# A change to a kernel

A Trainium2 kernel in raw Bass. Each change is traced through the code before it is run; then its result is given, and at the end why.

## The inputs

From the reference program:

~~~python
kernel_name = 'mk_xattn_ffn_d2_seqx_r8_62f09e'
~~~

The reference program's inputs, by name, type and shape:

~~~text
x: float32 [16, 128, 256]
ctx_2048: float32 [16, 128, 256]
L0_xattn_w: float32 [256]
L0_xattn_u: float32 [256]
L0_ffn_gate_w: float32 [16, 256]
L0_ffn_w13: float32 [16, 352, 256]
L0_ffn_w2: float32 [16, 256, 176]
L0_ffn_sw13: float32 [704, 256]
L0_ffn_sw2: float32 [256, 352]
L1_ffn_weight: float32 [256, 256]
L1_ffn_scale: float32 [256]
~~~

## The kernel

This version passes the check below. Parts that the changes do not touch are left out, as marked.

~~~python
from contextlib import ExitStack
import concourse.bass as bass
from concourse import mybir
# ... lines 4 to 10 stand in the diff
P = 128
BATCH, POS, FEAT = 16, 128, 256
HALF = FEAT // P
BB = 4
BLOCKS = BATCH // BB
TOK = BB * POS
EXPERTS, INNER, TOP_K = 16, 176, 6
SHARED = 2 * INNER
TILES = -(-(EXPERTS * INNER + SHARED) // P)
HEADS = 8
CH = POS // HEADS
PAIRS = HEADS // 2
STACK = 6 * CH
LN_EPS = 1e-5
# ... lines 25 to 31 stand in the diff
ROUTE_SCALE = H_SCALE * 0.5 / (W_SCALE * W_SCALE)
SLOTS = 3 * TILES
WKV_START = 23 - SLOTS
WKV_HALF = 13
# ... lines 36 to 41 stand in the diff
def attn_start(m):
    return SLOTS * (m // BB + 1) + 5 + ATTN_GAP * (m % BB)
def attn_steps(slot):
# ... lines 45 to 50 stand in the diff
        for m, a in attn_steps(slot):
            if 6 <= a < 14:
                score[("max", m, a - 6)] = len(score) + 1
            if a == 14:
# ... lines 55 to 62 stand in the diff
                misc[("ffn", m)] = len(misc) + 1
        for n, w in wkv_steps(slot):
            for h in range(HALF):
# ... lines 66 to 69 left out
                if w == 33 + 2 * h:
                    misc[("x2", n, h)] = len(misc) + 1
            if w == 38:
                misc[("gate", n)] = len(misc) + 1
# ... lines 74 to 81 stand in the diff
        def sb(name, shape, dt=F32):
            return ctx.enter_context(nc.sbuf_tensor(name, shape, dt))
        def bank(name):
            return ctx.enter_context(nc.psum_tensor(name, [P, 512], F32))
# ... lines 86 to 90 left out
        gw_hi = sb("gw_hi", [P, HALF, EXPERTS], F16)
        gw_lo = sb("gw_lo", [P, HALF, EXPERTS], F16)
        arena = sb("arena", [P, 9 * FEAT])
        stage = [arena[:, 3 * FEAT * i:3 * FEAT * (i + 1)] for i in range(3)]
# ... lines 95 to 104 stand in the diff
        neg_half = sb("neg_half", [P, BB])
        pos_half = sb("pos_half", [P, 1])
        res = [sb(f"res{i}", [P, BB, FEAT]) for i in range(3)]
# ... lines 108 to 125 left out
        ex = sb("ex", [P, BB, EXPERTS])
        small = sb("small", [P, 4, BB])
        probs = sb("probs", [P, BB, EXPERTS + 2])
# ... lines 129 to 136 stand in the diff
        t1 = sb("t1", [P, TOK])
        hb = [sb(f"hb{i}", [P, TOK]) for i in range(2)]
        h_hi = [sb(f"h_hi{i}", [P, TOK], F16) for i in range(2)]
        h_lo = [sb(f"h_lo{i}", [P, TOK], F16) for i in range(2)]
# ... lines 141 to 144 left out
        q = sb("q", [P, FEAT])
        q_hi = sb("q_hi", [P, FEAT], F32R)
# ... lines 147 to 158 stand in the diff
        rstd4 = sb("rstd4", [P, 1])
        x4n = sb("x4n", [P, FEAT])
# ... lines 161 to 170 stand in the diff
        consts_in = sem("consts_in")
        consts_set = sem("consts_set")
# ... lines 173 to 176 left out
        var_ready = sem("var_ready")
        rstd_ready = sem("rstd_ready")
# ... lines 179 to 183 left out
        vs_ready = sem("vs_ready")
        yk_ready = sem("yk_ready")
# ... lines 186 to 192 stand in the diff
        w2_lo_ready = sem("w2_lo_ready")
# ... lines 194 to 201 stand in the diff
        h_lo_ready = sem("h_lo_ready")
        y_done = sem("y_done")
# ... lines 204 to 210 left out
        q_lo_ready = sem("q_lo_ready")
        kraw_in = sem("kraw_in")
# ... lines 213 to 219 stand in the diff
        qz_in1 = sem("qz_in1")
# ... lines 221 to 230 stand in the diff
        misc_written = sem("misc_written")
        misc_read = sem("misc_read")
# ... lines 233 to 237 left out
        stored = sem("stored")
        stage_in = [sem(f"stage_in{i}") for i in range(3)]
# ... lines 240 to 249 stand in the diff
            def load_const(dst, src):
                sp.dma_start(dst, src).then_inc(consts_in, 16)
# ... lines 252 to 260 stand in the diff
                if n >= 3:
                    sp.wait_ge(x_in, 16 * (n - 2))
                if n >= 1:
                    sp.wait_ge(v_in, 32 * n)
                    sp.wait_ge(vs_ready, 4 * n)
# ... lines 266 to 276 stand in the diff
                    if j >= 3:
                        sp.wait_ge(w13_hi_ready, j - 2)
                        sp.wait_ge(w13_lo_ready, j - 2)
                        sp.wait_ge(w2_lo_ready, j - 2)
                        sp.wait_ge(stage_in[j % 3], 16 * (j // 3))
                    sp.dma_start(stage[j % 3], experts[j]).then_inc(stage_in[j % 3], 16)
            def attention(m, a):
                i = m % 2
# ... lines 285 to 291 stand in the diff
                        sp.wait_ge(w2_lo_ready, TILES)
                        for i in range(3):
                            sp.wait_ge(stage_in[i], 16 * len(range(i, TILES, 3)))
                    sp.dma_start(kraw, ctx_heads[m]).then_inc(kraw_in, 16)
                    sp.dma_start(vb, ctx_feat[m].rearrange("(h p) t -> p h t", p=P)).then_inc(vb_in, 16)
                if a == 2:
                    sp.wait_ge(q_hi_ready, m + 1)
                    if m >= 2:
                        sp.wait_ge(qz_in[i], 96 * (m // 2))
                    sp.dma_start(q_scratch[i, 0], q_hi[:, :].bitcast(F32)).then_inc(q_out[i], 16)
# ... lines 302 to 311 left out
                if a == 15:
                    sp.wait_ge(misc_read, misc_no[("shift", m)])
                    if m >= 2:
                        sp.wait_ge(shift_in, 32 * (m - 1))
                    sp.dma_start(m_scratch[i], shift[:, :].bitcast(F32)).then_inc(shift_out, 16)
                    sp.wait_ge(shift_out, 16 * (m + 1))
                    for half in range(2):
                        sp.dma_start(qz[i][STACK + half:STACK + half + 1, :, half * FEAT:(half + 1) * FEAT].bitcast(F32),
                                     m_scratch[i:i + 1, half * PAIRS:(half + 1) * PAIRS, :]).then_inc(shift_in, 16)
                if a == ATTN_LAST:
                    sp.wait_ge(res_ready, m + 1)
# ... lines 323 to 328 stand in the diff
                    wkv(n, w)
            sp.wait_ge(stored, 16 * BATCH)
        @block.gpsimd
        def _(pool):
            nc.gpsimd.memset(neg_half[:, :], -0.5).then_inc(consts_set, 1)
            nc.gpsimd.memset(pos_half[:, :], 0.5).then_inc(consts_set, 1)
            nc.gpsimd.memset(top[:, :, 0:1], NEG).then_inc(consts_set, 1)
# ... lines 336 to 353 stand in the diff
            def moe(slot):
                t, r = slot // 3, slot % 3
                if r == 2 and 0 <= t < TILES * BLOCKS:
                    pool.wait_ge(h_hi_ready, t + 1)
                    nc.gpsimd.tensor_tensor(h_lo[t % 2][:, :], hb[t % 2][:, :], h_hi[t % 2][:, :],
                                            ALU.subtract).then_inc(h_lo_ready, 1)
            def weights(slot):
                if slot % 3 == 0 and 0 <= slot // 3 + 3 < TILES:
# ... lines 362 to 364 left out
                    nc.gpsimd.tensor_tensor(w2_lo[:, j, :], stage[j % 3][:, 2 * FEAT:3 * FEAT], w2_hi[:, j, :],
                                            ALU.subtract).then_inc(w2_lo_ready, 1)
            def attention(m, a):
# ... lines 368 to 370 left out
                if a == 1:
                    pool.wait_ge(q_hi_ready, m + 1)
                    if m >= 1:
# ... lines 374 to 386 stand in the diff
                    pool.wait_ge(square_ready, m + 1)
                    nc.gpsimd.tensor_tensor(sc[:, 1:2], sc[:, 0:1], pos_half[:, :], ALU.pow).then_inc(norm_ready, 1)
            def wkv(n, w):
                if w == 0:
                    norm_scale(var_ready, 2 * n + 1, rstd[:, :], ve[:, :], BB, rstd_ready)
                if w == 30:
                    norm_scale(var_ready, 2 * n + 2, rstd[:, :], ve[:, :], BB, rstd_ready)
                for h in range(HALF):
                    c = 2 * n + h
                    if w == 7 + WKV_HALF * h:
                        pool.wait_ge(top_ready, c + 1)
                        nc.gpsimd.tensor_tensor(keep[:, :, :], top[:, :, 0:POS], top[:, :, 1:POS + 1],
                                                ALU.subtract).then_inc(gaps_ready, 1)
                        nc.gpsimd.tensor_tensor(take[:, :, :], kT[h][:, :, :], top[:, :, 1:POS + 1],
                                                ALU.subtract).then_inc(gaps_ready, 1)
                    if w == 9 + WKV_HALF * h:
                        if c == 0:
                            pool.wait_ge(v_in, 32)
                        elif h == 0:
                            pool.wait_ge(v_in, 32 * (n + 1))
                        pool.wait_ge(exps_ready, 3 * c + 3)
                        nc.gpsimd.tensor_tensor(take_v[:, :, :], take[:, :, :], vT[:, h, :, :], ALU.mult).then_inc(vs_ready, 1)
                        nc.gpsimd.tensor_tensor(now_v[:, :, :], now[:, :, :], vT[:, h, :, :], ALU.mult).then_inc(vs_ready, 1)
# ... lines 410 to 417 left out
        def _(act):
            def moe(slot):
# ... lines 420 to 432 left out
                if 0 <= n < BLOCKS and slot % SLOTS == 2:
# ... lines 434 to 436 left out
                    for c in range(HALF):
                        nc.scalar.activation(ysb[:, c, :], y_ps[c][:, :], ACT.Copy,
                                             scale=1.0 / (H_SCALE * W_SCALE)).then_inc(y_copied, 1)
# ... lines 440 to 447 left out
            def attention(m, a):
# ... lines 449 to 454 left out
                if a == 2:
                    act.wait_ge(kraw_in, 16 * (m + 1))
                    if m >= 2:
                        act.wait_ge(score_written, score_no[("exp", m - 2, 7)])
                    nc.scalar.activation(ks[i][0:STACK, :, :], kraw, ACT.Copy).then_inc(ks_hi_ready, 1)
                if a == 14:
                    act.wait_ge(misc_written, misc_no[("shift", m)])
                    if m >= 1:
                        act.wait_ge(shift_out, 16 * m)
                    nc.scalar.activation(shift[:, :], misc_ps[0:HEADS, 0:FEAT], ACT.Copy, scale=-1.0).then_inc(misc_read, 1)
                if 18 <= a < 26:
                    e = a - 18
# ... lines 467 to 480 stand in the diff
                                         ACT.Copy).then_inc(misc_read, 1)
# ... lines 482 to 484 left out
            def wkv(n, w):
                for h in range(HALF):
                    c = 2 * n + h
                    if w == 3 + h:
                        act.wait_ge(misc_written, misc_no[("k", n, h)])
                        nc.scalar.activation(kT[h][:, :, :], misc_ps[:, :].rearrange("p (b t) -> p b t", b=BB),
                                             ACT.Copy).then_inc(misc_read, 1)
                    if w == 8 + WKV_HALF * h:
                        if c == 0:
                            act.wait_ge(early_in, 16 * N_EARLY)
                        act.wait_ge(gaps_ready, 2 * c + 2)
                        nc.scalar.activation(keep[:, :, :], keep[:, :, :], ACT.Exp, bias=wu[:, h, 0:1]).then_inc(exps_ready, 1)
                        nc.scalar.activation(take[:, :, :], take[:, :, :], ACT.Exp).then_inc(exps_ready, 1)
                        act.wait_ge(own_ready, c + 1)
                        nc.scalar.activation(now[:, :, :], now[:, :, :], ACT.Exp).then_inc(exps_ready, 1)
                    if w == 33 + 2 * h:
                        if n >= 2:
                            act.wait_ge(up_ready, TILES * (n - 1))
                        act.wait_ge(misc_written, misc_no[("x2", n, h)])
                        nc.scalar.activation(xT_hi[n % 2][:, h, :], misc_ps[:, :], ACT.Copy).then_inc(x2_hi_ready, 1)
                if w == 38:
                    act.wait_ge(misc_read, misc_no[("gate", n)])
# ... lines 507 to 513 stand in the diff
                moe(slot)
# ... lines 515 to 520 left out
        def _(dve):
            steps = [0]
            def link(ins):
                steps[0] += 1
                ins.then_inc(dve_step, 1)
                dve.wait_ge(dve_step, steps[0])
            def norm_stats(xs, st, mean_var, var_eps, var_ready):
# ... lines 528 to 533 left out
                nc.vector.tensor_scalar(var_eps[0], var_eps[1], LN_EPS, None, ALU.add).then_inc(var_ready, 1)
            def moe(slot):
                t, r = slot // 3, slot % 3
                if 0 <= t < TILES * BLOCKS:
                    if r == 0:
                        dve.wait_ge(tanh_ready, t + 1)
# ... lines 540 to 553 stand in the diff
                    for c in range(2):
                        part = res[n % 3][:, 2 * c:2 * c + 2, :]
                        ins = nc.vector.tensor_tensor(part, part, y_ps[c][:, :].rearrange("p (b f) -> p b f", b=2), ALU.add)
# ... lines 557 to 569 left out
            def attention(m, a):
                xb = res[(m // BB) % 3][:, m % BB, :]
                if a == 0:
                    norm_stats([xb], [stats3[:, :]], [mv3[:, :]], (ve3[:, :], mv3[:, 1:2]), var3_ready)
                if a == 1:
# ... lines 575 to 577 left out
                    nc.vector.tensor_scalar(q[:, :], xb, mv3[:, 0:1], rstd3[:, 0:1], ALU.subtract, ALU.mult).then_inc(q_ready, 1)
                if a == 3:
                    dve.wait_ge(ks_hi_ready, m + 1)
                    low = ks[m % 2][64:STACK, :, :]
                    nc.vector.tensor_tensor(low, kraw[64:STACK, :, :], low.bitcast(F32), ALU.subtract).then_inc(ks_ready, 1)
                if 6 <= a < 14:
                    v = a - 6
                    p, tt = v // 2, v % 2
# ... lines 586 to 603 stand in the diff
                    dve.wait_ge(rstd4_ready, m + 1)
                    nc.vector.tensor_scalar(x4n[:, :], xb, mv4[:, 0:1], rstd4[:, 0:1], ALU.subtract, ALU.mult).then_inc(x4_ready, 1)
                if a == 33:
                    dve.wait_ge(misc_written, misc_no[("ffn", m)])
                    if m == 0:
                        dve.wait_ge(consts_in, 16 * N_CONSTS)
                    nc.vector.tensor_tensor(fo[:, :], misc_ps[:, 0:FEAT], ffn_s[:, :], ALU.mult).then_inc(misc_read, 1)
                    dve.wait_ge(misc_read, misc_no[("ffn", m)])
# ... lines 612 to 638 left out
            def wkv(n, w):
# ... lines 640 to 711 left out
                if w == 41:
                    for b in range(BB):
                        ins = nc.vector.max(top8[:, b, :], probs[:, b, :])
                    link(ins)
                    for b in range(BB):
# ... lines 717 to 737 stand in the diff
            nc.vector.scalar_tensor_tensor(gw_lo[:, :, :], gw[:, :, :], W_SCALE, gw_hi[:, :, :], ALU.mult,
                                           ALU.subtract).then_inc(gate_w_lo, 1)
            for slot in range(FIRST_SLOT, LAST_SLOT + 1):
# ... lines 741 to 744 left out
                for n, w in wkv_steps(slot):
                    wkv(n, w)
        @block.tensor
        def _(pe):
            def misc_free(key):
# ... lines 750 to 757 stand in the diff
                    for wt, xt in ((w13_hi, xT_hi), (w13_lo, xT_hi), (w13_hi, xT_lo)):
                        last = k == HALF - 1 and xt is xT_lo
# ... lines 760 to 762 left out
            def down(t):
# ... lines 764 to 769 left out
                for c in range(HALF):
                    cols = slice(c * P, (c + 1) * P)
# ... lines 772 to 776 left out
            def moe(slot):
                t, r = slot // 3, slot % 3
                n, j = t // TILES, t % TILES
                if 0 <= t < TILES * BLOCKS:
                    if r == 0:
                        if j == 0:
                            pe.wait_ge(misc_read, misc_no[("x2", n, 1)])
                        if n == 0:
                            pe.wait_ge(w13_lo_ready, j + 1)
                        if t >= 1:
# ... lines 787 to 798 stand in the diff
                if r == 2 and 0 <= t - 1 < TILES * BLOCKS:
                    down(t - 1)
                b = slot // SLOTS - 1
                if 0 <= b < BLOCKS and slot % SLOTS == 4:
                    pe.wait_ge(y_copied, 2 * (b + 1))
                    for bb in range(BB):
                        for c in range(HALF):
                            col = (bb % 2) * FEAT + c * P
                            ins = nc.tensor.transpose(y_ps[bb // 2][:, col:col + P], ysb[:, c, bb * P:(bb + 1) * P], eye_sb[:, :])
                    ins.then_inc(y_turned, 1)
            def attention(m, a):
                i = m % 2
                if 6 <= a < 14:
                    v = a - 6
                    p, tt = v // 2, v % 2
                    if v == 0:
                        pe.wait_ge(qz_in[i], 96 * (m // 2 + 1))
                        pe.wait_ge(ks_ready, m + 1)
# ... lines 817 to 828 stand in the diff
                if 18 <= a < 26:
                    e = a - 18
                    p, st = e // 2, e % 2
# ... lines 832 to 855 stand in the diff
                    for h in range(HALF):
                        ins = nc.tensor.transpose(misc_ps[:, h * P:(h + 1) * P], x4n[:, h * P:(h + 1) * P], eye_sb[:, :])
                    ins.then_inc(misc_written, 1)
                if a == 33:
                    misc_free(("ffn", m))
                    pe.wait_ge(misc_read, misc_no[("x4", m)])
                    for h in range(HALF):
                        ins = nc.tensor.matmul(misc_ps[:, 0:FEAT], x4T[:, h, :], ffn_sb[:, h, :], start=(h == 0), stop=(h == HALF - 1))
                    ins.then_inc(misc_written, 1)
            def wkv(n, w):
                for h in range(HALF):
                    if w == 3 + h:
                        misc_free(("k", n, h))
                        pe.wait_ge(xn_ready, 2 * n + 1)
                        for b in range(BB):
                            ins = nc.tensor.transpose(misc_ps[:, b * P:(b + 1) * P], xn[:, b, h * P:(h + 1) * P], eye_sb[:, :])
                        ins.then_inc(misc_written, 1)
                    if w == 16 + WKV_HALF * h:
                        misc_free(("y", n, h))
                        pe.wait_ge(yk_ready, 2 * n + h + 1)
                        for b in range(BB):
                            ins = nc.tensor.transpose(misc_ps[:, b * P:(b + 1) * P], yk[:, b, :], eye_sb[:, :])
                        ins.then_inc(misc_written, 1)
                    if w == 33 + 2 * h:
                        misc_free(("x2", n, h))
                        pe.wait_ge(xn_ready, 2 * n + 2)
                        for b in range(BB):
                            ins = nc.tensor.transpose(misc_ps[:, b * P:(b + 1) * P], xn[:, b, h * P:(h + 1) * P], eye_sb[:, :])
                        ins.then_inc(misc_written, 1)
                if w == 38:
                    misc_free(("gate", n))
                    pe.wait_ge(gate_w_lo, 1)
                    i = n % 2
                    for b in range(BB):
                        for k in range(HALF):
                            tok = slice(b * P, (b + 1) * P)
                            for xt, wt in ((xT_hi, gw_hi), (xT_lo, gw_hi), (xT_hi, gw_lo)):
                                ins = nc.tensor.matmul(misc_ps[:, b * EXPERTS:(b + 1) * EXPERTS], xt[i][:, k, tok], wt[:, k, :],
                                                       start=(k == 0 and xt is xT_hi and wt is gw_hi),
                                                       stop=(k == HALF - 1 and wt is gw_lo))
# ... lines 896 to 904 stand in the diff
            pe.wait_ge(consts_set, N_SET)
            for slot in range(FIRST_SLOT, LAST_SLOT + 1):
                moe(slot)
                for m, a in attn_steps(slot):
# ... lines 909 to 930 stand in the diff
    import concourse.bacc as bacc
    from concourse.bass_utils import run_bass_kernel_spmd
# ... lines 933 to 937 left out
    ctx_heads = np.concatenate([a, a, b, b, a, b], axis=1)
# ... lines 939 to 946 left out
    experts = np.concatenate([gate.reshape(TILES, P, FEAT), up.reshape(TILES, P, FEAT), w2], axis=2)
    arrays = {
        "x": x,
        "ctx_feat": c.transpose(0, 2, 1),
        "ctx_heads": ctx_heads,
        "experts": experts,
        "gate_w": arr(L0_ffn_gate_w).T.reshape(HALF, P, EXPERTS).transpose(1, 0, 2),
# ... lines 954 to 963 stand in the diff
    args = [nc.dram_tensor(name, v.shape, mybir.dt.from_np(v.dtype), kind="ExternalInput").ap() for name, v in arrays.items()]
    out = nc.dram_tensor("out", (BATCH, POS, FEAT), F32, kind="ExternalOutput").ap()
    build(nc, *args, out)
    r = run_bass_kernel_spmd(nc, [arrays], core_ids=[0])
    return r.results[0]["out"]
~~~

## The check

Each version is built for the chip and then run in the instruction-level simulator with its race detector on. The run must end, and the outputs must be finite and agree with the reference within bounds. A version can fail by a data race, a semaphore race, a deadlock, NaN or inf, wrong values, a read of memory that it has not written, or a refusal by the build. The simulator fills memory that was never written with NaN and refuses most reads of bytes that still belong to an earlier tile.

## Change 1, to the kernel above

~~~diff
--- before.py
+++ after.py
@@ -4,7 +4,6 @@
 F32 = mybir.dt.float32
 F32R = mybir.dt.float32r
 F16 = mybir.dt.float16
-BF16 = mybir.dt.bfloat16
 ALU = mybir.AluOpType
 ACT = mybir.ActivationFunctionType
 AX_X = mybir.AxisListType.X
@@ -25,7 +24,6 @@
 BALL_EPS = 1e-7
 MAX_NORM = 0.99
 NEG = -1e38
-BF16_ONE = 0x3F80
 CLAMP = 60.0
 W_SCALE = 64.0
 H_SCALE = 8.0
@@ -36,6 +34,7 @@
 ATTN_GAP = 18
 FIRST_SLOT = WKV_START
 ATTN_LAST = 38
+ROUTED = EXPERTS * INNER // P
 LAST_SLOT = SLOTS * BLOCKS + 5 + ATTN_GAP * (BB - 1) + ATTN_LAST
 def wkv_start(n):
     return WKV_START + SLOTS * n
@@ -45,6 +44,21 @@
     return [(m, slot - attn_start(m)) for m in range(BATCH) if 0 <= slot - attn_start(m) <= ATTN_LAST]
 def wkv_steps(slot):
     return [(n, slot - wkv_start(n)) for n in range(BLOCKS) if 0 <= slot - wkv_start(n) < SLOTS]
+def route_parts():
+    parts, landed, had = [], [], [0, 0, 0]
+    for r in range(ROUTED * BLOCKS):
+        j = r % ROUTED
+        cuts = []
+        row = j * P
+        while row < (j + 1) * P:
+            e = row // INNER
+            end = min((e + 1) * INNER, (j + 1) * P)
+            cuts.append((e, row - j * P, end - j * P))
+            row = end
+        had[r % 3] += len(cuts)
+        parts.append(cuts)
+        landed.append(16 * had[r % 3])
+    return parts, landed
 def bank_uses():
     misc, score = {}, {}
     for slot in range(FIRST_SLOT, LAST_SLOT + 1):
@@ -55,8 +69,8 @@
                 misc[("shift", m)] = len(misc) + 1
             if 18 <= a < 26:
                 score[("exp", m, a - 18)] = len(score) + 1
-            if a == 28:
-                misc[("sums", m)] = len(misc) + 1
+            if a == 29:
+                misc[("att", m)] = len(misc) + 1
             if a == 32:
                 misc[("x4", m)] = len(misc) + 1
             if a == 33:
@@ -74,8 +88,11 @@
             if w == 46:
                 misc[("route", n)] = len(misc) + 1
     return misc, score
-def build(nc, x, ctx_feat, ctx_heads, experts, gate_w, decay_bonus, ffn_w, ffn_scale, rows_of, sums_of, eye, eye_b, out):
+def build(nc, x, ctx_feat, ctx_heads, experts, gate_w, decay_bonus, ffn_w, ffn_scale, eye, out):
     misc_no, score_no = bank_uses()
+    score_of = {no: key for key, no in score_no.items()}
+    parts, parts_in = route_parts()
+    c_scratch = nc.dram_tensor("c_scratch", (2, EXPERTS, TOK), F32, kind="Internal").ap()
     q_scratch = nc.dram_tensor("q_scratch", (2, 2, P, FEAT), F32, kind="Internal").ap()
     m_scratch = nc.dram_tensor("m_scratch", (2, HEADS, FEAT), F32, kind="Internal").ap()
     with ExitStack() as ctx:
@@ -95,10 +112,7 @@
         ysb = arena[:, 0:HALF * TOK].rearrange("p (h t) -> p h t", h=HALF)
         kraw = arena[0:STACK, 4 * FEAT:8 * FEAT].rearrange("p (a k) -> p a k", a=PAIRS)
         vb = arena[:, 8 * FEAT:9 * FEAT].rearrange("p (h t) -> p h t", h=HALF)
-        rows_sb = sb("rows_sb", [96, TILES * P], BF16)
-        sums_sb = sb("sums_sb", [P, P])
         eye_sb = sb("eye_sb", [P, P])
-        eye_b_sb = sb("eye_b_sb", [P, P], BF16)
         wu = sb("wu", [P, HALF, 2])
         ffn_sb = sb("ffn_sb", [P, HALF, FEAT])
         ffn_s = sb("ffn_s", [P, FEAT])
@@ -129,8 +143,8 @@
         top8 = sb("top8", [P, BB, 8])
         rest = sb("rest", [P, BB, EXPERTS + 2])
         route = sb("route", [P, BB, EXPERTS])
-        route3 = sb("route3", [P, BB, 96], BF16)
-        cT = [sb(f"cT{i}", [96, TOK], BF16) for i in range(2)]
+        cT = sb("cT", [EXPERTS, TOK])
+        cb = [sb(f"cb{i}", [P, TOK]) for i in range(3)]
         xT_hi = [sb(f"xT_hi{i}", [P, HALF, TOK], F16) for i in range(2)]
         xT_lo = [sb(f"xT_lo{i}", [P, HALF, TOK], F16) for i in range(2)]
         th = sb("th", [P, TOK])
@@ -147,12 +161,15 @@
         q_lo = sb("q_lo", [P, FEAT], F32R)
         qz = [sb(f"qz{i}", [P, PAIRS, 2 * FEAT], F32R) for i in range(2)]
         ks = [sb(f"ks{i}", [P, PAIRS, FEAT], F32R) for i in range(2)]
-        vz = sb("vz", [P, HALF, HEADS * (P + CH)])
+        v_hi = sb("v_hi", [P, HALF, HEADS, CH + 1], F16)
+        v_lo = sb("v_lo", [P, HALF, HEADS, CH + 1], F16)
         mx = sb("mx", [P, HALF, HEADS])
         shift = sb("shift", [HEADS, FEAT], F32R)
         pr = [sb(f"pr{i}", [P, 2 * FEAT]) for i in range(2)]
-        sums = sb("sums", [P, FEAT])
-        rsum = sb("rsum", [P, FEAT])
+        pr_hi = [sb(f"pr_hi{i}", [P, 2 * FEAT], F16) for i in range(2)]
+        pr_lo = [sb(f"pr_lo{i}", [P, 2 * FEAT], F16) for i in range(2)]
+        rsum = sb("rsum", [P, HALF * HEADS])
+        att = sb("att", [P, HALF, POS])
         stats4 = sb("stats4", [P, 6])
         mv4 = sb("mv4", [P, 2])
         ve4 = sb("ve4", [P, 1])
@@ -161,10 +178,11 @@
         x4T = sb("x4T", [P, HALF, POS])
         fo = sb("fo", [P, FEAT])
         sc = sb("sc", [P, 12])
-        gate_ps, up_ps, route_ps = bank("gate_ps"), bank("up_ps"), bank("route_ps")
+        gate_ps, up_ps = bank("gate_ps"), bank("up_ps")
         y_ps = [bank("y_ps0"), bank("y_ps1")]
-        score_ps, av_ps, misc_ps = bank("score_ps"), bank("av_ps"), bank("misc_ps")
-        misc_b = misc_ps[:, :].bitcast(BF16)
+        score_ps = [bank("score_ps0"), bank("score_ps1")]
+        av_ps, misc_ps = bank("av_ps"), bank("misc_ps")
+        av = av_ps[:, 0:HALF * HEADS * (CH + 1)].rearrange("p (g c) -> p g c", c=CH + 1)
         def sem(name):
             return ctx.enter_context(nc.semaphore(name))
         early_in = sem("early_in")
@@ -186,7 +204,6 @@
         x2_hi_ready = sem("x2_hi_ready")
         dve_step = sem("dve_step")
         logits_exp = sem("logits_exp")
-        split_ready = sem("split_ready")
         w13_hi_ready = sem("w13_hi_ready")
         w13_lo_ready = sem("w13_lo_ready")
         w2_hi_ready = sem("w2_hi_ready")
@@ -194,8 +211,16 @@
         gate_ready = sem("gate_ready")
         tanh_ready = sem("tanh_ready")
         gate_used = sem("gate_used")
-        route_ready = sem("route_ready")
         route_used = sem("route_used")
+        route_set = sem("route_set")
+        route_out = sem("route_out")
+        route_in = [sem(f"route_in{i}") for i in range(3)]
+        max_read = sem("max_read")
+        exp_read = sem("exp_read")
+        pr_hi_ready = sem("pr_hi_ready")
+        pr_lo_ready = sem("pr_lo_ready")
+        v_hi_ready = sem("v_hi_ready")
+        att_ready = sem("att_ready")
         up_ready = sem("up_ready")
         h_ready = sem("h_ready")
         h_hi_ready = sem("h_hi_ready")
@@ -213,7 +238,7 @@
         ks_hi_ready = sem("ks_hi_ready")
         ks_ready = sem("ks_ready")
         vb_in = sem("vb_in")
-        vz_ready = sem("vz_ready")
+        v_ready = sem("v_ready")
         q_out0 = sem("q_out0")
         q_out1 = sem("q_out1")
         qz_in0 = sem("qz_in0")
@@ -221,10 +246,7 @@
         shift_out = sem("shift_out")
         shift_in = sem("shift_in")
         score_written = sem("score_written")
-        score_read = sem("score_read")
         av_done = sem("av_done")
-        sums_set = sem("sums_set")
-        av_read = sem("av_read")
         var4_ready = sem("var4_ready")
         rstd4_ready = sem("rstd4_ready")
         x4_ready = sem("x4_ready")
@@ -240,10 +262,8 @@
         q_out = [q_out0, q_out1]
         qz_in = [qz_in0, qz_in1]
         N_EARLY = 3
-        N_CONSTS = 5
-        N_SET = 16
-        def heads_view(flat, st, h):
-            return flat[:, st, h * P:(h + 1) * P]
+        N_CONSTS = 2
+        N_SET = 12
         block = ctx.enter_context(nc.Block())
         @block.sync
         def _(sp):
@@ -252,9 +272,7 @@
             sp.dma_start(wu[:, :, :], decay_bonus).then_inc(early_in, 16)
             sp.dma_start(eye_sb[:, :], eye).then_inc(early_in, 16)
             sp.dma_start(gw[:, :, :], gate_w).then_inc(early_in, 16)
-            def wkv(n, w):
-                if w != 0:
-                    return
+            def load(n):
                 if n >= 3:
                     sp.wait_ge(stored, 16 * BB * (n - 2))
                 sp.dma_start(res[n % 3][:, :, :], x[BB * n:BB * n + BB].rearrange("b t c -> t b c")).then_inc(x_in, 16)
@@ -266,11 +284,32 @@
                 for h in range(HALF):
                     sp.dma_start(vT[:, h, :, :], ctx_feat[BB * n:BB * n + BB, h * P:(h + 1) * P, :].rearrange("b p t -> p b t")).then_inc(v_in, 16)
                 if n == 0:
-                    load_const(eye_b_sb[:, :], eye_b.bitcast(BF16))
-                    load_const(rows_sb[:, :], rows_of.bitcast(BF16))
-                    load_const(sums_sb[:, :], sums_of)
                     load_const(ffn_sb[:, :, :], ffn_w)
                     load_const(ffn_s[:, :], ffn_scale.partition_broadcast(P))
+            def wkv(n, w):
+                if w == 0:
+                    load(n)
+                if w == 47:
+                    sp.wait_ge(misc_read, misc_no[("route", n)])
+                    if n >= 1:
+                        sp.wait_ge(route_out, 16 * n)
+                    if n >= 2:
+                        for i in range(3):
+                            last = max(r for r in range(ROUTED * (n - 1)) if r % 3 == i)
+                            sp.wait_ge(route_in[i], parts_in[last])
+                    sp.dma_start(c_scratch[n % 2], cT[:, :]).then_inc(route_out, 16)
+            def route(slot):
+                t = (slot + 3) // 3
+                n, j = t // TILES, t % TILES
+                if slot % 3 == 0 and 0 <= t < TILES * BLOCKS and j < ROUTED:
+                    r = ROUTED * n + j
+                    if j == 0:
+                        sp.wait_ge(route_out, 16 * (n + 1))
+                    if r >= 3:
+                        sp.wait_ge(route_used, r - 2)
+                        sp.wait_ge(route_in[r % 3], parts_in[r - 3])
+                    for e, a, b in parts[r]:
+                        sp.dma_start(cb[r % 3][a:b, :], c_scratch[n % 2, e].partition_broadcast(b - a)).then_inc(route_in[r % 3], 16)
             def weights(slot):
                 if slot % 3 == 0 and 0 <= slot // 3 + 5 < TILES:
                     j = slot // 3 + 5
@@ -285,7 +324,7 @@
                 if a == 0:
                     if m >= 1:
                         sp.wait_ge(ks_ready, m)
-                        sp.wait_ge(vz_ready, m)
+                        sp.wait_ge(v_ready, m)
                         sp.wait_ge(kraw_in, 16 * m)
                         sp.wait_ge(vb_in, 16 * m)
                     else:
@@ -323,6 +362,7 @@
                     sp.dma_start(out[m], res[(m // BB) % 3][:, m % BB, :]).then_inc(stored, 16)
             for slot in range(FIRST_SLOT, LAST_SLOT + 1):
                 weights(slot)
+                route(slot)
                 for m, a in attn_steps(slot):
                     attention(m, a)
                 for n, w in wkv_steps(slot):
@@ -336,18 +376,11 @@
             nc.gpsimd.memset(num_s[:, :, 0:1], 0.0).then_inc(consts_set, 1)
             nc.gpsimd.memset(den_s[:, :, 0:1], 0.0).then_inc(consts_set, 1)
             nc.gpsimd.memset(probs[:, :, EXPERTS:EXPERTS + 2], 3.0).then_inc(consts_set, 1)
-            nc.gpsimd.memset(route3[:, :, :], 0.0).then_inc(consts_set, 1)
-            nc.gpsimd.memset(sums[:, :], 0.0).then_inc(consts_set, 1)
-            nc.gpsimd.memset(vz[:, :, :], 0.0).then_inc(consts_set, 1)
+            nc.gpsimd.memset(v_hi[:, :, :, CH:CH + 1], 1.0).then_inc(consts_set, 1)
+            nc.gpsimd.memset(v_lo[:, :, :, CH:CH + 1], 0.0).then_inc(consts_set, 1)
             for i in range(2):
                 nc.gpsimd.memset(qz[i][:, :, :].bitcast(F32), 0.0).then_inc(consts_set, 1)
-            pool.wait_ge(consts_set, 13)
-            nc.gpsimd.memset(route3[:, :, EXPERTS:EXPERTS + 1], ROUTE_SCALE).then_inc(consts_set, 1)
-            for h in range(HEADS):
-                col = h * P + (96 + h if h < PAIRS else h - PAIRS)
-                ins = nc.gpsimd.memset(vz[:, :, col:col + 1], 1.0)
-                if h >= HEADS - 2:
-                    ins.then_inc(consts_set, 1)
+            pool.wait_ge(consts_set, N_SET)
             def norm_scale(var_ready, no, dst, src, width, rstd_ready):
                 pool.wait_ge(var_ready, no)
                 nc.gpsimd.tensor_tensor(dst, src, neg_half[:, 0:width], ALU.pow).then_inc(rstd_ready, 1)
@@ -374,13 +407,18 @@
                         pool.wait_ge(q_out[(m - 1) % 2], 32 * ((m - 1) // 2 + 1))
                     nc.gpsimd.tensor_tensor(q_lo[:, :], q[:, :], q_hi[:, :].bitcast(F32), ALU.subtract).then_inc(q_lo_ready, 1)
                 if a == 10:
-                    pool.wait_ge(vb_in, 16 * (m + 1))
-                    if m >= 1:
-                        pool.wait_ge(av_done, 8 * m)
+                    pool.wait_ge(v_hi_ready, 2 * (m + 1))
                     for st in range(HALF):
-                        dst = vz[:, st, :].rearrange("p (h c) -> p h c", h=HEADS)[:, :, 0:CH]
-                        ins = nc.gpsimd.tensor_copy(dst, vb[:, st, :].rearrange("p (h c) -> p h c", h=HEADS))
-                    ins.then_inc(vz_ready, 1)
+                        ins = nc.gpsimd.tensor_tensor(v_lo[:, st, :, 0:CH], vb[:, st, :].rearrange("p (h c) -> p h c", h=HEADS),
+                                                      v_hi[:, st, :, 0:CH], ALU.subtract)
+                    ins.then_inc(v_ready, 1)
+                if 19 <= a < 27:
+                    e = a - 19
+                    pool.wait_ge(pr_hi_ready, 8 * m + e + 1)
+                    if 8 * m + e >= 2:
+                        pool.wait_ge(av_done, 8 * m + e - 1)
+                    nc.gpsimd.tensor_tensor(pr_lo[e % 2][:, :], pr[e % 2][:, :], pr_hi[e % 2][:, :],
+                                            ALU.subtract).then_inc(pr_lo_ready, 1)
                 if a == 30:
                     norm_scale(var4_ready, m + 1, rstd4[:, :], ve4[:, :], 1, rstd4_ready)
                 if a == 35:
@@ -467,14 +505,19 @@
                     no = score_no[("exp", m, e)]
                     act.wait_ge(score_written, no)
                     if 8 * m + e >= 2:
+                        act.wait_ge(pr_lo_ready, 8 * m + e - 1)
+                    nc.scalar.activation(pr[e % 2][:, :], score_ps[no % 2][:, :], ACT.Exp, scale=1.0 / CH).then_inc(exp_read, 1)
+                    act.wait_ge(exp_read, 8 * m + e + 1)
+                    if 8 * m + e >= 2:
                         act.wait_ge(av_done, 8 * m + e - 1)
-                    nc.scalar.activation(pr[e % 2][:, :], score_ps[:, :], ACT.Exp, scale=1.0 / CH).then_inc(score_read, 1)
-                if a == 27:
-                    act.wait_ge(av_done, 8 * (m + 1))
-                    if m == 0:
-                        act.wait_ge(consts_set, N_SET)
-                    nc.scalar.activation(sums[96:96 + PAIRS, :], av_ps[96:96 + PAIRS, 0:FEAT], ACT.Copy).then_inc(sums_set, 1)
-                    nc.scalar.activation(sums[0:PAIRS, :], av_ps[0:PAIRS, FEAT:2 * FEAT], ACT.Copy).then_inc(sums_set, 1)
+                    nc.scalar.activation(pr_hi[e % 2][:, :], pr[e % 2][:, :], ACT.Copy).then_inc(pr_hi_ready, 1)
+                if a == 10:
+                    act.wait_ge(vb_in, 16 * (m + 1))
+                    if m >= 1:
+                        act.wait_ge(av_done, 8 * m)
+                    for st in range(HALF):
+                        nc.scalar.activation(v_hi[:, st, :, 0:CH], vb[:, st, :].rearrange("p (h c) -> p h c", h=HEADS),
+                                             ACT.Copy).then_inc(v_hi_ready, 1)
                 if a == 32:
                     act.wait_ge(misc_written, misc_no[("x4", m)])
                     nc.scalar.activation(x4T[:, :, :], misc_ps[:, 0:FEAT].rearrange("p (h t) -> p h t", h=HALF),
@@ -507,7 +550,9 @@
                     nc.scalar.activation(ex[:, :, :], lg[:, :, :], ACT.Exp, scale=1.0 / W_SCALE).then_inc(logits_exp, 1)
                 if w == 46:
                     act.wait_ge(misc_written, misc_no[("route", n)])
-                    nc.scalar.activation(cT[n % 2][:, :], misc_b[0:96, 0:TOK], ACT.Copy).then_inc(misc_read, 1)
+                    if n >= 1:
+                        act.wait_ge(route_out, 16 * n)
+                    nc.scalar.activation(cT[:, :], misc_ps[0:EXPERTS, :], ACT.Copy).then_inc(misc_read, 1)
             act.wait_ge(early_in, 16 * N_EARLY)
             nc.scalar.activation(gw_hi[:, :, :], gw[:, :, :], ACT.Copy, scale=W_SCALE).then_inc(gate_w_hi, 1)
             for slot in range(FIRST_SLOT, LAST_SLOT + 1):
@@ -540,14 +585,21 @@
                         nc.vector.scalar_tensor_tensor(t1[:, :], th[:, :], 1.0, gate_ps[:, :], ALU.add,
                                                        ALU.mult).then_inc(gate_used, 1)
                     if r == 1:
+                        j = t % TILES
                         dve.wait_ge(gate_used, t + 1)
-                        dve.wait_ge(route_ready, t + 1)
-                        nc.vector.tensor_tensor(t1[:, :], t1[:, :], route_ps[:, :], ALU.mult).then_inc(route_used, 1)
-                        dve.wait_ge(route_used, t + 1)
+                        if j < ROUTED:
+                            c = ROUTED * (t // TILES) + j
+                            dve.wait_ge(route_in[c % 3], parts_in[c])
+                            nc.vector.tensor_tensor(t1[:, :], t1[:, :], cb[c % 3][:, :], ALU.mult).then_inc(route_used, 1)
+                            dve.wait_ge(route_used, c + 1)
                         dve.wait_ge(up_ready, t + 1)
                         if t >= 2:
                             dve.wait_ge(h_lo_ready, t - 1)
-                        nc.vector.tensor_tensor(hb[t % 2][:, :], t1[:, :], up_ps[:, :], ALU.mult).then_inc(h_ready, 1)
+                        if j < ROUTED:
+                            nc.vector.tensor_tensor(hb[t % 2][:, :], t1[:, :], up_ps[:, :], ALU.mult).then_inc(h_ready, 1)
+                        else:
+                            nc.vector.scalar_tensor_tensor(hb[t % 2][:, :], t1[:, :], ROUTE_SCALE, up_ps[:, :], ALU.mult,
+                                                           ALU.mult).then_inc(h_ready, 1)
                 n = slot // SLOTS - 1
                 if 0 <= n < BLOCKS and slot % SLOTS == 4:
                     dve.wait_ge(y_turned, n + 1)
@@ -586,18 +638,19 @@
                     no = score_no[("max", m, v)]
                     dve.wait_ge(score_written, no)
                     dst = mx[:, tt, :].rearrange("q (a p) -> q a p", a=2)[:, :, p]
-                    nc.vector.tensor_reduce(dst, score_ps[:, :].rearrange("q (a k) -> q a k", a=2), AX_X,
-                                            ALU.max).then_inc(score_read, 1)
+                    nc.vector.tensor_reduce(dst, score_ps[no % 2][:, :].rearrange("q (a k) -> q a k", a=2), AX_X,
+                                            ALU.max).then_inc(max_read, 1)
                 if a == 28:
-                    dve.wait_ge(misc_written, misc_no[("sums", m)])
-                    nc.vector.reciprocal(rsum[:, :], misc_ps[:, 0:FEAT]).then_inc(misc_read, 1)
-                    dve.wait_ge(misc_read, misc_no[("sums", m)])
+                    dve.wait_ge(av_done, 8 * (m + 1))
+                    link(nc.vector.reciprocal(rsum[:, :], av[:, :, CH]))
+                    if m >= 1:
+                        dve.wait_ge(misc_written, misc_no[("att", m - 1)])
+                    nc.vector.tensor_tensor(att[:, :, :].rearrange("p t (h c) -> p (t h) c", h=HEADS), av[:, :, 0:CH],
+                                            rsum[:, :].unsqueeze(2).to_broadcast([P, HALF * HEADS, CH]), ALU.mult).then_inc(att_ready, 1)
                 if a == 29:
-                    x_lo, x_hi = res[(m // BB) % 3][0:64, m % BB, :], res[(m // BB) % 3][64:P, m % BB, :]
-                    nc.vector.tensor_tensor(rsum[0:64, :], rsum[0:64, :], av_ps[0:64, 0:FEAT], ALU.mult)
-                    nc.vector.tensor_tensor(rsum[64:P, :], rsum[64:P, :], av_ps[64:P, FEAT:2 * FEAT], ALU.mult).then_inc(av_read, 1)
-                    dve.wait_ge(av_read, m + 1)
-                    link(nc.vector.tensor_tensor(xb, xb, rsum[:, :], ALU.add))
+                    dve.wait_ge(misc_written, misc_no[("att", m)])
+                    nc.vector.tensor_tensor(xb, xb, misc_ps[:, 0:FEAT], ALU.add).then_inc(misc_read, 1)
+                    dve.wait_ge(misc_read, misc_no[("att", m)])
                 if a == 30:
                     norm_stats([xb], [stats4[:, :]], [mv4[:, :]], (ve4[:, :], mv4[:, 1:2]), var4_ready)
                 if a == 31:
@@ -717,21 +770,15 @@
                         ins = nc.vector.match_replace(rest[:, b, :], top8[:, b, :], probs[:, b, :], 0.0)
                     link(ins)
                 if w == 42:
+                    if n >= 1:
+                        dve.wait_ge(misc_written, misc_no[("route", n - 1)])
                     link(nc.vector.tensor_tensor(route[:, :, :], probs[:, :, 0:EXPERTS], rest[:, :, 0:EXPERTS], ALU.subtract))
                     link(nc.vector.tensor_reduce(small[:, 2, :], route[:, :, :], AX_X, ALU.add))
                     link(nc.vector.tensor_scalar(small[:, 2, :], small[:, 2, :], 1e-20, None, ALU.add))
                     link(nc.vector.reciprocal(small[:, 3, :], small[:, 2, :]))
                     link(nc.vector.tensor_scalar(small[:, 3, :], small[:, 3, :], ROUTE_SCALE, None, ALU.mult))
-                    link(nc.vector.tensor_tensor(route[:, :, :], route[:, :, :],
-                                                 small[:, 3, :].unsqueeze(2).to_broadcast([P, BB, EXPERTS]), ALU.mult))
-                if w == 43:
-                    if n >= 1:
-                        dve.wait_ge(misc_written, misc_no[("route", n - 1)])
-                    link(nc.vector.tensor_copy(route3[:, :, 0:EXPERTS], route[:, :, :]))
-                    link(nc.vector.tensor_tensor(route[:, :, :], route[:, :, :], route3[:, :, 0:EXPERTS], ALU.subtract))
-                    link(nc.vector.tensor_copy(route3[:, :, 32:32 + EXPERTS], route[:, :, :]))
-                    link(nc.vector.tensor_tensor(route[:, :, :], route[:, :, :], route3[:, :, 32:32 + EXPERTS], ALU.subtract))
-                    nc.vector.tensor_copy(route3[:, :, 64:64 + EXPERTS], route[:, :, :]).then_inc(split_ready, 1)
+                    nc.vector.tensor_tensor(route[:, :, :], route[:, :, :],
+                                            small[:, 3, :].unsqueeze(2).to_broadcast([P, BB, EXPERTS]), ALU.mult).then_inc(route_set, 1)
             for i in range(2):
                 nc.vector.memset(ks[i][STACK:P, :, :].bitcast(F32), 1.0).then_inc(consts_set, 1)
             dve.wait_ge(gate_w_hi, 1)
@@ -750,8 +797,9 @@
                 if misc_no[key] > 1:
                     pe.wait_ge(misc_read, misc_no[key] - 1)
             def score_free(key):
-                if score_no[key] > 1:
-                    pe.wait_ge(score_read, score_no[key] - 1)
+                if score_no[key] > 2:
+                    kind, m, u = score_of[score_no[key] - 2]
+                    pe.wait_ge(max_read if kind == "max" else exp_read, 8 * m + u + 1)
             def rows(bank_ap, n, j, gu):
                 i = n % 2
                 for k in range(HALF):
@@ -787,12 +835,6 @@
                             pe.wait_ge(gate_used, t)
                         rows(gate_ps[:, :], n, j, 0).then_inc(gate_ready, 1)
                     if r == 1:
-                        if j == 0:
-                            pe.wait_ge(misc_read, misc_no[("route", n)])
-                        if t >= 1:
-                            pe.wait_ge(route_used, t)
-                        nc.tensor.matmul(route_ps[:, :], rows_sb[:, j * P:(j + 1) * P], cT[n % 2][:, :], start=True,
-                                         stop=True).then_inc(route_ready, 1)
                         if t >= 1:
                             pe.wait_ge(h_ready, t)
                         rows(up_ps[:, :], n, j, 1).then_inc(up_ready, 1)
@@ -817,12 +859,12 @@
                     score_free(("max", m, v))
                     for half in range(2):
                         col = half * FEAT + tt * P
-                        ins = nc.tensor.matmul(score_ps[:, half * FEAT:(half + 1) * FEAT], qz[i][0:STACK, p, col:col + P],
+                        ins = nc.tensor.matmul(score_ps[score_no[("max", m, v)] % 2][:, half * FEAT:(half + 1) * FEAT], qz[i][0:STACK, p, col:col + P],
                                                ks[i][0:STACK, p, :], start=True, stop=True)
                     ins.then_inc(score_written, 1)
                 if a == 14:
                     misc_free(("shift", m))
-                    pe.wait_ge(score_read, score_no[("max", m, 7)])
+                    pe.wait_ge(max_read, 8 * (m + 1))
                     for tt in range(HALF):
                         ins = nc.tensor.transpose(misc_ps[0:HEADS, tt * P:(tt + 1) * P], mx[:, tt, :], eye_sb[:, :])
                     ins.then_inc(misc_written, 1)
@@ -832,24 +874,32 @@
                     if e == 0:
                         pe.wait_ge(shift_in, 32 * (m + 1))
                     score_free(("exp", m, e))
-                    nc.tensor.matmul(score_ps[:, :], ks[i][0:STACK + 2, p, st * P:(st + 1) * P], qz[i][0:STACK + 2, p, :],
+                    nc.tensor.matmul(score_ps[score_no[("exp", m, e)] % 2][:, :], ks[i][0:STACK + 2, p, st * P:(st + 1) * P], qz[i][0:STACK + 2, p, :],
                                      start=True, stop=True).then_inc(score_written, 1)
-                if 19 <= a < 27:
-                    e = a - 19
+                if 20 <= a < 28:
+                    e = a - 20
                     p, st = e // 2, e % 2
                     if e == 0:
-                        pe.wait_ge(vz_ready, m + 1)
+                        pe.wait_ge(v_ready, m + 1)
                         if m >= 1:
-                            pe.wait_ge(av_read, m)
-                    pe.wait_ge(score_read, score_no[("exp", m, e)])
-                    nc.tensor.matmul(av_ps[:, 0:FEAT], heads_view(vz, st, p), pr[e % 2][:, 0:FEAT], start=(e == 0),
-                                     stop=(e == 7), skip_group_check=True)
-                    nc.tensor.matmul(av_ps[:, FEAT:2 * FEAT], heads_view(vz, st, p + PAIRS), pr[e % 2][:, FEAT:2 * FEAT],
-                                     start=False, stop=(e == 7), skip_group_check=True).then_inc(av_done, 1)
-                if a == 28:
-                    misc_free(("sums", m))
-                    pe.wait_ge(sums_set, 2 * (m + 1))
-                    nc.tensor.matmul(misc_ps[:, 0:FEAT], sums_sb[:, :], sums[:, :], start=True, stop=True).then_inc(misc_written, 1)
+                            pe.wait_ge(att_ready, m)
+                    pe.wait_ge(pr_lo_ready, 8 * m + e + 1)
+                    for half in range(2):
+                        h = p + PAIRS * half
+                        for tt in range(HALF):
+                            cols = slice(half * FEAT + tt * P, half * FEAT + (tt + 1) * P)
+                            dst = av[:, tt * HEADS + h, :]
+                            for pt, vt in ((pr_hi, v_hi), (pr_hi, v_lo), (pr_lo, v_hi)):
+                                first = e == 0 and half == 0 and tt == 0 and pt is pr_hi and vt is v_hi
+                                ins = nc.tensor.matmul(dst, pt[e % 2][:, cols], vt[:, st, h, :], start=first,
+                                                       stop=(e == 7 and pt is pr_lo), skip_group_check=True)
+                    ins.then_inc(av_done, 1)
+                if a == 29:
+                    misc_free(("att", m))
+                    pe.wait_ge(att_ready, m + 1)
+                    for tt in range(HALF):
+                        ins = nc.tensor.transpose(misc_ps[:, tt * P:(tt + 1) * P], att[:, tt, :], eye_sb[:, :])
+                    ins.then_inc(misc_written, 1)
                 if a == 32:
                     misc_free(("x4", m))
                     pe.wait_ge(x4_ready, m + 1)
@@ -896,9 +946,9 @@
                     ins.then_inc(misc_written, 1)
                 if w == 46:
                     misc_free(("route", n))
-                    pe.wait_ge(split_ready, n + 1)
+                    pe.wait_ge(route_set, n + 1)
                     for b in range(BB):
-                        ins = nc.tensor.transpose(misc_b[0:96, b * P:(b + 1) * P], route3[:, b, :], eye_b_sb[:, :])
+                        ins = nc.tensor.transpose(misc_ps[0:EXPERTS, b * P:(b + 1) * P], route[:, b, :], eye_sb[:, :])
                     ins.then_inc(misc_written, 1)
             pe.wait_ge(early_in, 16 * N_EARLY)
             pe.wait_ge(consts_in, 16 * N_CONSTS)
@@ -909,22 +959,6 @@
                     attention(m, a)
                 for n, w in wkv_steps(slot):
                     wkv(n, w)
-def expert_rows():
-    import numpy as np
-    sel = np.zeros((96, TILES * P), np.uint16)
-    for r in range(EXPERTS * INNER + SHARED):
-        e = min(r // INNER, EXPERTS)
-        sel[e, r] = BF16_ONE
-        if e < EXPERTS:
-            sel[32 + e, r] = sel[64 + e, r] = BF16_ONE
-    return sel
-def head_sums():
-    import numpy as np
-    sel = np.zeros((P, P), np.float32)
-    for w in range(POS):
-        h = w // CH
-        sel[96 + h if h < PAIRS else h - PAIRS, w] = 1
-    return sel
 def kernel(x, ctx_2048, L0_xattn_w, L0_xattn_u, L0_ffn_gate_w, L0_ffn_w13, L0_ffn_w2, L0_ffn_sw13, L0_ffn_sw2,
            L1_ffn_weight, L1_ffn_scale):
     import numpy as np
@@ -954,10 +988,7 @@
         "decay_bonus": np.stack([arr(L0_xattn_w), arr(L0_xattn_u)], 1).reshape(HALF, P, 2).transpose(1, 0, 2),
         "ffn_w": arr(L1_ffn_weight).reshape(HALF, P, FEAT).transpose(1, 0, 2),
         "ffn_scale": arr(L1_ffn_scale),
-        "rows_of": expert_rows(),
-        "sums_of": head_sums(),
         "eye": np.eye(P, dtype=np.float32),
-        "eye_b": np.eye(P, dtype=np.uint16) * np.uint16(BF16_ONE),
     }
     arrays = {name: np.ascontiguousarray(v) for name, v in arrays.items()}
     nc = bacc.Bacc("TRN2", target_bir_lowering=False, num_devices=1)
~~~

### Trace

**Step 1, the hunks in order.**
- Constants: BF16 and BF16_ONE go, `ROUTED = EXPERTS * INNER // P` comes.
- `route_parts()` builds cuts and cumulative DMA counts per `r % 3`.
- `bank_uses`: ("sums", a=28) becomes ("att", a=29).
- Signature: `rows_of`, `sums_of`, `eye_b` go; DRAM `c_scratch` comes.
- SBUF: out go rows_sb, sums_sb, eye_b_sb, route3, vz, sums and the double cT. In come one cT, `cb[3]`, v_hi/v_lo, pr_hi/pr_lo and att; rsum shrinks.
- PSUM: route_ps goes, `score_ps` becomes two banks, `av` is a 16 x 17 view.
- Semaphores: new route_set, route_out, route_in[3], max_read, exp_read, pr_*_ready, v_*, att_ready.
- N_CONSTS 5 to 2, N_SET 16 to 12.
- SP: `load`, w=47 store of cT, `route(slot)`.
- Pool: memsets, v_lo, pr_lo. ACT: pr_hi, v_hi, cT.
- DVE: moe r=1, max, a=28/29, w=42. PE: score banks, AV, att, route.

**Step 2, constants and space.** Do the start-up counts match? Pool memsets: neg_half, pos_half, top, num_s, den_s, probs (6), v_hi and v_lo columns (2), qz (2), giving 10; DVE adds two for ks. The total is 12, equal to N_SET. Only ffn_sb and ffn_s use `load_const`, so 2 is right. Banks: gate, up, y0, y1, score0, score1, av, misc make 8. SBUF removed is about 21248 bytes per partition (vz 9216, rows_sb 6400, others); added is about 14464. Space shrinks.

**Step 3, route cuts.** EXPERTS*INNER = 2816 = 22*128, so ROUTED = 22 with no mixed tile. Tile 0: (0,0,128). Tile 1: rows 128..256 give (0,0,48) and (1,48,128). Tile 21: rows 2688..2816 are all expert 15. TILES = 25, so tiles 22 to 24 are shared and take the constant. ROUTE_SCALE = 4/4096 is what the old column EXPERTS held. Values agree; the zero padding of the last 32 rows is set in unprinted lines, with gate and up rows unchanged by the diff.

**Step 4, the cT path.** SLOTS = 75, `wkv_start(n)` = -52+75n. w=46 is slot -6, w=47 slot -5, and the first `route` is slot -3 (t=0). DVE ends w=42 with `.then_inc(route_set, 1)`; PE waits `route_set, n + 1`, transposes [128,16] blocks to `misc_ps[0:EXPERTS, ...]`; ACT copies to cT; SP waits `misc_read, misc_no[("route", n)]` and stores. Can ACT overwrite cT while the DMA reads it? `act.wait_ge(route_out, 16 * n)` closes that. Can DVE overwrite `route` too early? `misc_written, misc_no[("route", n - 1)]` stands before the first write.

**Step 5, c_scratch and cb.** At n=2, slot 145, c_scratch[0] is rewritten; SP waits each `route_in[i]` to the last r below 22, all readers of block 0. At n=3 the bound is r<44. Reads of block n wait `route_out, 16 * (n + 1)`. Could two cuts on one semaphore mislead a wait? r is issued only after `route_in[r % 3]` reached `parts_in[r - 3]`, and the DVE waits `parts_in[c]`, the full sum of both cuts. r+3 needs `route_used` r+1, which follows that wait. Each value therefore means all data landed, as the Trainium skill's DMA page demands for shared semaphores. cb reuse: r=3 waits route_used 1, the multiply of r=0. For r=87: route_used 85, which is tile 84. Closed.

**Step 6, does SP stall anyone?** Tile t's rows are issued at slot 3t-3 and used at 3t+1; the wait is on the DVE at slot 3t-8. w=47 waits on ACT one slot earlier. No printed wait points forward.

**Step 7, score banks.** Writer and readers all use `score_no[...] % 2`. `score_free` maps no-2 to its kind. In the overlap, m at a=24 and m+1 at a=6: exp(m,6) follows, then max(m+1,0) waits for exp(m,5), 8m+6 on exp_read; exp(m,7) waits for exp(m,6); max(m+1,1) waits for max(m+1,0). Counts 8m+u+1 are right, and each semaphore has one engine incrementing it. a=14 waits all eight maxima.

**Step 8, pr.** With g = 8m+e, ACT writes `pr[e % 2]` after pr_lo_ready g-1, which implies Pool finished g-2, itself after pr_hi of g-2. It waits exp_read g+1 before reading pr back, then av_done g-1 before writing pr_hi. Pool waits pr_hi_ready g+1 and av_done g-1; PE waits pr_lo_ready g+1. First trips g=0,1 need no reuse wait. Same-slot cycle? ACT at a=18+e needs PE AV e-2 at that slot, which needs Pool from slot a=17+e, already served by ACT earlier. No cycle.

**Step 9, V.** ACT at a=10 waits vb_in and av_done 8m; m-1 is then at a=28 or 31, past its last AV at 27. Pool waits `v_hi_ready, 2 * (m + 1)`. SP reloads vb after v_ready m, which covers both readers. The ones and zero columns come from consts_set, awaited by PE.

**Step 10, AV accumulation.** Only e=0, half 0, tt 0, hi*hi has start. The skill's PSUM page says this clears the bank's bits on the quadrants written (all four, M=128); later first writes overwrite and the rest add. Destinations are disjoint 17-column slices, 272 of 512 columns. Head p+4*half matches the column halves of qz. fp16 operands are matched in type, and the three products drop only lo*lo. The next clear waits `att_ready, m`. Missing `stop` on earlier heads has no effect on hardware by that page, and `skip_group_check=True` is set.

**Step 11, att.** `link` orders rsum before the multiply; only one input is PSUM. The view (t h) matches `tt * HEADS + h`. PE's transposes give [pos, feature], the shape of xb. The DVE adds, increments misc_read once, and waits for it before a=30. Old att is protected by ("att", m-1).

**Step 12, misc order.** Does a=29 collide? Its slots fall at w = 11, 29, 47, 65. At w=29 PE writes att before y, as `bank_uses` counts. At w=47 the previous use is route, read by ACT in the slot before. At w=11 it follows k, read at w=4. The y reader's lines are left out, but y at w=16 has its skipped reader 13 slots of room before att at 29. No wait is inverted.

**Step 13, DVE moe.** The shared branch, `scalar_tensor_tensor(..., t1, ROUTE_SCALE, up_ps, ...)`, has one PSUM input and follows gate_used t+1. PE's up write still waits h_ready t. The SP-local function `route` does not shadow the DVE's tensor. Closed.

**Step 14, weighing.** No fault survived. The riskiest new access is the cb broadcast reload against the DVE multiply, closed by `sp.wait_ge(route_used, r - 2)` together with `route_in[c % 3], parts_in[c]`; next is the single-start AV bank. The forecast is a pass, with residual doubt in unprinted lines.

Verdict before the run: it passes the check (chance of passing: 85 in 100).

### Result

The version passed the check.

## Why change 1 passed

A near version failed with a data race:

~~~text
RaceCondition: Single-core race (core 0)
READ(neg_half) without proper synchronization with prior op WRITE(neg_half) which is Pool instruction #5, but this READ is only synchronized with Pool instructions through #4.
Prior Instruction I-954 :  PL Memset out=[dt.float32@neg_half_set:[[4, 128], [1, 4]]] mode=Const constant=3204448256  update:S[consts_set]++1
Current Instruction I-965 :  PL TensorTensor wait:S[var_ready]>=1 out=[dt.float32@rstd_set:[[4, 128], [1, 4]]] in=[dt.float32@ve_set:[[4, 128], [1, 4]], dt.float32@neg_half_set:[[4, 128], [1, 4]]] op=AluOpType.pow  update:S[rstd_ready]++1
~~~

From that version to this one:

~~~diff
--- before.py
+++ after.py
@@ -381,4 +381,5 @@
             for i in range(2):
                 nc.gpsimd.memset(qz[i][:, :, :].bitcast(F32), 0.0).then_inc(consts_set, 1)
+            pool.wait_ge(consts_set, N_SET)
             def norm_scale(var_ready, no, dst, src, width, rstd_ready):
                 pool.wait_ge(var_ready, no)
~~~

The most breakable place is Pool's start-up. The change removes `pool.wait_ge(consts_set, 13)` with the later memsets and puts `pool.wait_ge(consts_set, N_SET)` there. `N_SET = 12` is 10 Pool memsets plus two DVE memsets of `ks`. The counter reaches 12 only when all have completed. DVE issues its two before its first wait shown after them, so the wait can end.

The near version lacks exactly this line. There `norm_scale` waits only on `var_ready`, which DVE raises. Its first `pow` reads `neg_half`, which Pool itself wrote. The message names the pair: memset I-954 (Pool instruction #5) and TensorTensor I-965, ordered only through #4. The rule, from the message: a Pool read of bytes that an earlier Pool instruction wrote needs a wait or an explicit drain covering that write; queue order is not taken as enough. The skill's GPSIMD page says that consecutive Pool instructions are no barrier between Q7 cores; the hazard it describes is a read of partitions that a different core wrote, while both instructions here start at the same partition and cover all 128, so the ground for this pair is the message.

In the earlier passing kernel the 13 (11 Pool, two DVE) covered `neg_half`. The new wait also covers `pos_half`, read at a == 35.

The other new hand-offs have printed waits: `route_used` and `route_in` for `cb`, `pr_lo_ready` for `pr`, `av_done` for `pr_hi` and `pr_lo`. Nothing here was run on a chip.

The trace in hindsight. The forecast was right, but the trace reached it without the risk that the near version exposes. Step 2 checked that 12 increments exist, and step 9 named only PE as waiting on them; no step lists Pool's own wait before `neg_half` is read.

Step 5 is false in "route_used 85, which is tile 84": count 85 covers routed index 84, which is tile 93 (n = 3, j = 18).

Step 6 is false for j below 3 after the first block: "the wait is on the DVE at slot 3t-8". For t = 25, r - 3 = 19, multiplied at slot 58, which is 3t-17. The conclusions stand.

Steps 3 and 12 rested partly on left-out lines (padding, the y reader); the pass settles those doubts for the simulator.

To carry over. When a change trims start-up memsets on Pool and moves the wait that followed them, check that Pool's first instruction that reads them still stands behind a wait or an explicit drain that covers them; another engine's wait alone does not order Pool's own read.
